# A change to a kernel

A Trainium2 kernel in raw Bass. Each change is traced through the code before it is run; then its result is given, and at the end why.

## The inputs

From the reference program:

~~~python
kernel_name = 'mk_early_fusion_d1_tok_img768_r4_32cb4b'
~~~

The reference program's inputs, by name, type and shape:

~~~text
x: float32 [64, 3, 224, 224]
txt: float32 [64, 32, 192]
L0_tok_W: float32 [192, 768]
L0_tok_b: float32 [192]
L0_tok_class_token: float32 [1, 192]
L0_tok_pos_embed: float32 [197, 192]
L0_attn_Wq: float32 [192, 768]
L0_attn_Wk: float32 [192, 768]
L0_attn_Wv: float32 [192, 384]
L0_attn_Wg: float32 [192, 384]
L0_attn_Wo: float32 [384, 192]
L0_attn_gn_weight: float32 [384]
L0_attn_gn_bias: float32 [384]
L0_ffn_gate_w: float32 [8, 192]
L0_ffn_gate_b: float32 [8]
L0_ffn_W1: float32 [8, 192, 192]
L0_ffn_B1: float32 [8, 192]
L0_ffn_W3: float32 [8, 192, 192]
L0_ffn_B3: float32 [8, 192]
L0_ffn_W2: float32 [8, 96, 192]
L0_ffn_B2: float32 [8, 192]
L0_ffn_Ws1: float32 [192, 192]
L0_ffn_Bs1: float32 [192]
L0_ffn_Ws3: float32 [192, 192]
L0_ffn_Bs3: float32 [192]
L0_ffn_Ws2: float32 [96, 192]
L0_ffn_Bs2: float32 [192]
~~~

## The kernel

This version passes the check below. Parts that the changes do not touch are left out, as marked.

~~~python
from contextlib import ExitStack
import concourse.bass as bass
from concourse import mybir
P = 128
F32 = mybir.dt.float32
F32R = mybir.dt.float32r
ALU = mybir.AluOpType
ACT = mybir.ActivationFunctionType
AX_X = mybir.AxisListType.X
IMAGES = 64
PAIRS = IMAGES // 2
D = 192
DB = D - P
PATCHES = 196
PDIM = 768
PCH = PDIM // P
TXT = 32
T = PATCHES + 1 + TXT
TT = 2 * T
SECOND = T - P
CH = 4
IMG_ROWS1 = P - TXT
H = 6
DQK = 128
DV = 64
HV = H * DV
HVC = HV // P
SC = T + (T - P)
E = 8
G = 4
I = 96
E1 = E + 1
HID = E1 * I
FC = -(-HID // P)
# ... lines 35 to 39 left out
LO_ROW = 32
W_V = 2 * H * DQK
W_G = W_V + HV
# ... lines 43 to 57 stand in the diff
    ctx = ExitStack()
    with ctx:
        def sb(name, shape, dt=F32):
            return ctx.enter_context(nc.sbuf_tensor(name, shape, dt))
        def sem(name):
            return ctx.enter_context(nc.semaphore(name))
# ... lines 64 to 70 stand in the diff
        b_13 = sb("b_13", [P, FC, 4])
        ident = sb("ident", [P, P])
        heads64 = sb("heads64", [P, P])
        rot_tab = sb("rot_tab", [P, 4, T])
        mask = sb("mask", [P, H, SC])
        sel = sb("sel", [P, FC, P], F32R)
# ... lines 77 to 89 stand in the diff
        hid2 = sb("hid2", [P, CH, D])
        outp = sb("outp", [P, CH, D])
# ... lines 92 to 95 left out
        mv2 = sb("mv2", [P, CH, 2])
        rstd2 = sb("rstd2", [P, CH])
# ... lines 98 to 107 stand in the diff
        prob = sb("prob", [P, 2, SC])
        rbn = sb("rbn", [P, 2 * HVC, 6])
        rmv = sb("rmv", [P, 2 * HVC, 2])
# ... lines 111 to 124 stand in the diff
            return qk[:, 4 * c, :]
        def gate(c):
            return qk[:, 4 * c + 1, :]
        psA = ctx.enter_context(nc.psum_tensor("psA", [P, 4, 512], F32))
        psF = ctx.enter_context(nc.psum_tensor("psF", [P, 4, 512], F32))
# ... lines 130 to 133 left out
        s_zero = sem("s_zero")
        s_set = sem("s_set")
        s_sel = sem("s_sel")
# ... lines 137 to 143 left out
        s_x1T = sem("s_x1T")
        s_x1hi = sem("s_x1hi")
# ... lines 146 to 152 left out
        s_gproj = sem("s_gproj")
# ... lines 154 to 166 left out
        s_res = sem("s_res")
        s_ln2 = sem("s_ln2")
        s_rstd2 = sem("s_rstd2")
        s_norm2 = sem("s_norm2")
        s_x2T = sem("s_x2T")
# ... lines 172 to 177 stand in the diff
        s_combhi = sem("s_combhi")
        s_comblo = sem("s_comblo")
        s_spread = sem("s_spread")
        s_weight = sem("s_weight")
        s_up = sem("s_up")
        s_up1 = sem("s_up1")
        s_prod = sem("s_prod")
# ... lines 185 to 187 left out
        s_glu = sem("s_glu")
        s_exout = sem("s_exout")
        s_down = sem("s_down")
        s_out = sem("s_out")
        s_store = sem("s_store")
        QKV = 2 * H + CH
        LN_OPS = 2 * CH + 1
        GN_OPS = 16
# ... lines 196 to 202 stand in the diff
            return not isinstance(p, int) or p > 0
        def body(steps, p):
            ahead = not isinstance(p, int) or p < PAIRS - 1
            def do(name, *args):
                if name in steps:
                    steps[name](*args)
            def ex(name, *args):
                if later(p):
                    do(name, p - 1, *args)
            def nxt(name):
# ... lines 213 to 247 stand in the diff
                    steps[name](0)
            body(steps, 0)
            body(steps, 1)
# ... lines 251 to 259 stand in the diff
        @block.sync
        def _(sp):
            n = [0]
            def const(dst, src):
                n[0] += 1
                sp.dma_start(dst, src).then_inc(s_const, 16)
            for i in range(2 * len(PIECES)):
                lo, hi = PIECES[i // 2]
# ... lines 268 to 299 left out
            def load(p):
                if later(p):
                    sp.wait_ge(s_tok, nth(1, p, -1))
                else:
                    sp.wait_ge(s_zero, 1)
                sp.dma_start(patch[:, :, 1:1 + PATCHES], a["patches"][bass.ds(p, 1), :, :, :].rearrange(
                    "a p c t -> (a p) c t")).then_inc(s_patch, 16)
            def embed_text(p):
                if later(p):
                    sp.wait_ge(s_hid2, nth(2, p, -1))
# ... lines 310 to 329 stand in the diff
            def project(p, n):
                if n < 2 * H:
                    pool.wait_ge(s_swap, 2 * nth(2 * H, p, n))
                    s = swap[:, n % 2, :].rearrange("p (b t) -> p b t", b=2)
                    k = 2 * (n % 2) + 1
                    nc.gpsimd.tensor_tensor(s, s, rot_tab[:, k:k + 1, :].to_broadcast([P, 2, T]),
# ... lines 336 to 340 left out
            def attn_scale(p):
                for c in range(HVC):
                    pool.wait_ge(s_scaled, nth(2 * HVC, p, 2 * c + 1))
# ... lines 344 to 362 stand in the diff
                lo, hi = PIECES[i // 2]
                dst = (wA_hi if i % 2 == 0 else wB_hi)[:, lo:hi]
                act.wait_ge(s_stage[i % 2], (16 if i % 2 == 0 else 32) * (i // 2 + 1))
# ... lines 366 to 372 stand in the diff
                if later(p):
                    act.wait_ge(s_gproj, nth(HVC, p, -1))
# ... lines 375 to 380 stand in the diff
                if n < 2 * H:
                    if n >= 2 or later(p):
                        act.wait_ge(s_rot, nth(2 * H, p, n - 2))
                    nc.scalar.activation(swap[0:64, n % 2, :], bank[64:P, 0:TT], ACT.Copy).then_inc(s_swap, 1)
                    nc.scalar.activation(swap[64:P, n % 2, :], bank[0:64, 0:TT], ACT.Copy).then_inc(s_swap, 1)
                else:
                    if n == 2 * H and later(p):
                        act.wait_ge(s_pv, nth(2 * H, p, -1))
                    nc.scalar.activation(val[:, n - 2 * H, :], bank[:, 0:HV], ACT.Copy).then_inc(s_val, 1)
            def mix(p, h):
                if h % 2 == 1:
                    c = h // 2
                    act.wait_ge(s_pv, nth(2 * H, p, 2 * h + 1))
                    nc.scalar.activation(ret(c), psA[:, 3 - c % 2, 0:TT], ACT.Copy).then_inc(s_ret, 1)
            def attn_gate(p):
                for c in range(HVC):
                    act.wait_ge(s_gproj, nth(HVC, p, c))
                    nc.scalar.activation(gate(c), psA[:, c, 0:TT], ACT.Tanh, scale=0.5).then_inc(s_tanh, 1)
            def split2(p):
# ... lines 400 to 409 stand in the diff
            def combine(p):
# ... lines 411 to 440 stand in the diff
                dve.wait_ge(s_whi, i + 1)
                if i % 2 == 0:
# ... lines 443 to 449 stand in the diff
            nc.vector.tensor_tensor(embed[:, 0, :], embed[:, 0, :], hid[:, 0, :], ALU.add).then_inc(s_set, 1)
            nc.vector.tensor_tensor(embed[0:IMG_ROWS1, 1, :], embed[0:IMG_ROWS1, 1, :], hid[0:IMG_ROWS1, 1, :],
                                    ALU.add).then_inc(s_set, 1)
# ... lines 453 to 459 stand in the diff
                dve.wait_ge(s_tok, nth(1, p, 0))
                nc.vector.tensor_tensor(hid4[:, :, 0, :], psA[:, 0:2, 0:D],
                                        embed[:, 0:1, :].to_broadcast([P, 2, D]), ALU.add).then_inc(s_hid, 1)
                nc.vector.tensor_tensor(hid4[0:IMG_ROWS1, :, 1, :], psA[0:IMG_ROWS1, 0:2, D:2 * D],
                                        embed[0:IMG_ROWS1, 1:2, :].to_broadcast([IMG_ROWS1, 2, D]),
                                        ALU.add).then_inc(s_hid, 1)
            def layer_norm(p, src, bn, mv, rstd, s_stat, s_rstd, s_done):
# ... lines 467 to 473 left out
                nc.vector.tensor_tensor(rstd[:, :], mv[:, :, 1], rstd[:, :], ALU.add).then_inc(s_stat, 1)
                dve.wait_ge(s_rstd, nth(1, p, 0))
                for c in range(CH):
                    nc.vector.tensor_scalar(normed[:, c, :], src[:, c, :], mv[:, c, 0:1], rstd[:, c:c + 1],
                                            ALU.subtract, ALU.mult).then_inc(s_done, 1)
# ... lines 479 to 511 stand in the diff
                        dve.wait_ge(s_wo, nth(2, p, -1))
                    k = 2 * (n % 2)
                    nc.vector.tensor_tensor(qk[:, n, :].rearrange("p (b t) -> p b t", b=2),
# ... lines 515 to 522 stand in the diff
                    dve.wait_ge(s_score, nth(2 * H, p, n))
                    if h > 0 or later(p):
                        dve.wait_ge(s_pv, nth(2 * H, p, n - 2))
                    nc.vector.tensor_tensor(prob[:, b, :], psA[:, b, 0:SC], mask[:, h, :], ALU.mult).then_inc(s_prob, 1)
            def mix(p, h):
# ... lines 528 to 532 left out
            def group_norm(p):
# ... lines 534 to 540 left out
                for i in range(2 * HVC):
                    last = nc.vector.bn_aggr(rmv[:, i, :], rbn[:, i, :])
# ... lines 543 to 557 left out
            def attn_scale(p):
# ... lines 559 to 581 left out
            def route(p):
# ... lines 583 to 589 left out
                def rank(values, n, ties, out):
# ... lines 591 to 594 left out
                    b_ = cmp_b[:, 0:CH * n * n]
# ... lines 596 to 598 left out
                    link(nc.vector.tensor_tensor(b4, other, own, ALU.is_equal))
                    link(nc.vector.tensor_tensor(by_row(b_, n * n), by_row(b_, n * n),
# ... lines 601 to 608 stand in the diff
                dve.wait_ge(s_exp, nth(1, p, 0))
                link(nc.vector.reduce_sum(few[:, 1, 0:CH], by_row(lg[:, 1, :], E), axis=AX_X))
                link(nc.vector.reciprocal(few[:, 2, 0:CH], few[:, 1, 0:CH]))
                link(nc.vector.tensor_tensor(by_row(lg[:, 2, :], E), by_row(lg[:, 1, :], E),
                                             few[:, 2, 0:CH, None].to_broadcast([P, CH, E]), ALU.mult))
                link(nc.vector.tensor_tensor(by_row(lg[:, 3, :], E), by_row(lg[:, 2, :], E),
# ... lines 615 to 621 left out
                rank(lg[:, 4, :], E, tie_e[:, :], lg[:, 0, :])
                if later(p):
                    dve.wait_ge(s_combT, nth(1, p, -1))
                nc.vector.scalar_tensor_tensor(comb[:, :, 0:E], by_row(lg[:, 0, :], E), 2.0, by_row(lg[:, 2, :], E),
                                               ALU.is_lt, ALU.mult).then_inc(s_top, 1)
# ... lines 627 to 648 stand in the diff
                dve.wait_ge(s_prod, nth(2 * FC, p, 2 * c + 1))
# ... lines 650 to 696 stand in the diff
                    pe.wait_ge(s_hid2, nth(2, p, -1))
                for b in range(2):
                    for k in range(2):
                        m, t0 = (P, 0) if k == 0 else (IMG_ROWS1, SECOND)
                        for c in range(PCH):
                            last = nc.tensor.matmul(psA[0:m, b, k * D:(k + 1) * D], patch[:, 2 * c + b, t0:t0 + m],
                                                    w_tok[:, c, :], start=(c == 0), stop=(c == PCH - 1))
                last.then_inc(s_tok, 1)
            def to_columns(bankA, bankB, s_done):
                for c in range(CH):
                    t = slice(row_col(c), row_col(c) + P)
                    last = nc.tensor.transpose(bankA[:, t], normed[:, c, 0:P], ident[:, :])
                last.then_inc(s_done, 1)
                for c in range(CH):
                    t = slice(row_col(c), row_col(c) + P)
                    last = nc.tensor.transpose(bankB[0:DB, t], normed[:, c, P:D], ident[:, :])
                last.then_inc(s_done, 1)
# ... lines 714 to 719 left out
            def project(p, n):
                bank = psA[:, n % 4, :]
# ... lines 722 to 724 left out
                elif n >= 4:
                    pe.wait_ge(s_swap, 2 * nth(2 * H, p, n - 4))
                    pe.wait_ge(s_cos, nth(2 * H, p, n - 4))
# ... lines 728 to 736 stand in the diff
                for b in range(2):
                    if h == 0:
                        pe.wait_ge(s_val, nth(CH, p, b))
                    else:
                        pe.wait_ge(s_prob, nth(2 * H, p, 2 * h - 2 + b))
                    t0 = b * T
# ... lines 743 to 746 left out
            def mix(p, h):
                c = h // 2
                bank = psA[:, 3 - c % 2, :]
                rows = slice(64 * (h % 2), 64 * (h % 2) + 64)
# ... lines 751 to 762 left out
            def group_norm(p):
                pe.wait_ge(s_ret, nth(HVC, p, HVC - 1))
                pe.wait_ge(s_gn, nth(GN_OPS, p, 8))
                nc.tensor.matmul(psA[:, 3, 0:4 * HVC], heads64[:, :], rmv[:, :, :].rearrange("p i s -> p (i s)"),
                                 start=True, stop=True).then_inc(s_gnsum, 1)
            def attn_gate(p):
# ... lines 769 to 775 stand in the diff
                    for k in range(2):
                        t0 = row_col(2 * b + k)
                        for c in range(HVC):
                            last = nc.tensor.matmul(psA[:, b, k * D:(k + 1) * D], ret(c)[:, t0:t0 + P], w_o[:, c, :],
                                                    start=(c == 0), stop=(c == HVC - 1))
                    last.then_inc(s_wo, 1)
# ... lines 782 to 839 stand in the diff
    pos = np.arange(T, dtype=np.float32)
    inv_freq = np.float32(1.0) / np.float32(10000.0) ** (np.arange(half, dtype=np.float32) / np.float32(half))
    angles = (inv_freq[:, None] * pos[None, :]).astype(np.float32).astype(np.float64)
    zeta = (np.arange(half, dtype=np.float64) + half) / DQK
    rot = np.zeros((P, 4, T), np.float32)
# ... lines 845 to 859 left out
    sel = np.zeros((P, FC * P), np.float32)
# ... lines 861 to 867 left out
def kernel(x, txt, L0_tok_W, L0_tok_b, L0_tok_class_token, L0_tok_pos_embed, L0_attn_Wq, L0_attn_Wk, L0_attn_Wv,
# ... lines 869 to 875 left out
    def f(v):
        return np.asarray(v)
    def experts(w, ws):
        return np.concatenate([f(w), f(ws)[None]]).transpose(1, 0, 2).reshape(D, HID, 2)
# ... lines 880 to 892 stand in the diff
    ps = 16
    patches = f(x).reshape(PAIRS, 2, 3, n, ps, n, ps).transpose(0, 2, 4, 6, 1, 3, 5)
    patches = patches.reshape(PAIRS, PCH, P, 2, PATCHES).transpose(0, 2, 1, 3, 4).reshape(PAIRS, P, PCH * 2, PATCHES)
# ... lines 896 to 918 left out
~~~

## The check

Each version is built for the chip and then run in the instruction-level simulator with its race detector on. The run must end, and the outputs must be finite and agree with the reference within bounds. A version can fail by a data race, a semaphore race, a deadlock, NaN or inf, wrong values, a read of memory that it has not written, or a refusal by the build. The simulator fills memory that was never written with NaN and refuses most reads of bytes that still belong to an earlier tile. The race detector takes semaphore waits and drains, with what follows from them, as order. Queue order serves between TensorE's matmuls and transposes, except in the row-tile case below; on another engine it does not order a compute instruction's write after an earlier compute instruction's read, whatever the distance. It also counts as data races, when nothing orders them, two engines on one PSUM bank and 32-partition quadrant, reads included; two matmuls from different row tiles of one tiling mode into one bank and quadrant; and two Pool instructions in which different Q7 cores both read or both write the same 16 partitions, the cores being counted from each operand's start partition. A wait on an engine's compute instruction covers its earlier compute instructions. Most reads of SBUF or PSUM bytes last written under another tensor's name are refused, padding included.

## Change 1, to the kernel above

~~~diff
--- before.py
+++ after.py
@@ -43,15 +43,20 @@
 W_F = W_G + HV
 def ffn_rows(c):
     return P if c < FC - 1 else LAST
-SPLIT = W_F + 4 * P
-W_R = SPLIT
-W_UP = SPLIT + E
-def ffn_col(c, part):
-    base = W_F if c == 0 else W_UP + (c - 1) * 4 * P
-    return base + part * ffn_rows(c)
-WCOLS = W_UP + 4 * (HID - P)
-UPC = WCOLS - W_UP
-PIECES = [(0, W_UP // 2), (W_UP // 2, W_UP), (W_UP, W_UP + UPC // 2), (W_UP + UPC // 2, WCOLS)]
+W_R = W_F
+W_UP = W_R + E
+WCOLS = W_UP + 4 * HID
+FFC = WCOLS - W_F
+PIECES = ([(i * W_F // 2, (i + 1) * W_F // 2) for i in range(2)]
+          + [(W_F + i * 1156, min(W_F + (i + 1) * 1156, WCOLS)) for i in range(3)])
+PIECE = max(b - a for a, b in PIECES)
+def up_col(c, part):
+    return W_UP + c * 4 * P + part * ffn_rows(c)
+ROUND = ([("logits",)] + [("up", 0, part) for part in range(4)] + [("route",)] + [("up", 1, part) for part in range(4)]
+         + [("combine",), ("spread", 0), ("spread", 1)]
+         + [x for c in range(2, FC) for x in [("up", c, part) for part in range(4)] + [("spread", c)]])
+def bank_of(*item):
+    return ROUND.index(item) % 4
 def row_col(c):
     return (c // 2) * T + (c % 2) * SECOND
 def fusion_kernel(nc, a):
@@ -64,7 +69,7 @@
         wA_hi = sb("wA_hi", [P, WCOLS], F32R)
         wA_lo = sb("wA_lo", [P, WCOLS], F32R)
         wB_hi = sb("wB_hi", [P, WCOLS], F32R)
-        wB_lo = sb("wB_lo", [P, UPC], F32R)
+        wB_lo = sb("wB_lo", [P, FFC], F32R)
         w_tok = sb("w_tok", [P, PCH, D])
         w_o = sb("w_o", [P, HVC, D])
         w_2 = sb("w_2", [P, FC, D])
@@ -77,13 +82,13 @@
         tie_g = sb("tie_g", [P, G * G])
         tie_e = sb("tie_e", [P, E * E])
         embed = sb("embed", [P, 2, D])
-        b_2f = sb("b_2f", [LO_ROW + E1, D])
         b_2hi = sb("b_2hi", [LO_ROW + E1, D], F32R)
         b_2lo = sb("b_2lo", [LO_ROW + E1, D], F32R)
         gate_b = sb("gate_b", [P, E])
         gn_w = sb("gn_w", [P, HVC])
         gn_b = sb("gn_b", [P, HVC])
         neg_half = sb("neg_half", [P, 2 * H])
+        zeros = sb("zeros", [P, 1, 1])
         patch = sb("patch", [P, PCH * 2, 1 + PATCHES])
         hid = sb("hid", [P, CH, D])
         normed = sb("normed", [P, CH, D])
@@ -98,10 +103,11 @@
         x1A_hi = sb("x1A_hi", [P, TT], F32R)
         x1A_lo = sb("x1A_lo", [P, TT], F32R)
         x1B = sb("x1B", [P, TT], F32R)
+        x1B_z = sb("x1B_z", [P, TT], F32R)
         x2A_hi = sb("x2A_hi", [P, TT], F32R)
         x2A_lo = sb("x2A_lo", [P, TT], F32R)
         x2B = sb("x2B", [P, TT], F32R)
-        x2B_up = sb("x2B_up", [P, TT], F32R)
+        x2B_z = sb("x2B_z", [P, TT], F32R)
         swap = sb("swap", [P, 2, TT])
         qk = sb("qk", [P, 2 * H, TT])
         val = sb("val", [P, CH, HV])
@@ -111,14 +117,15 @@
         gn = sb("gn", [P, 8, 2 * HVC])
         lg = sb("lg", [P, 5, CH * E])
         few = sb("few", [P, 6, CH * G])
-        cmp_a = sb("cmp_a", [P, CH * E * E])
-        cmp_b = sb("cmp_b", [P, CH * E * E])
+        flat = prob[:, :, :].rearrange("p b s -> p (b s)")
+        cmp_a, cmp_b = flat[:, 0:CH * E * E], flat[:, CH * E * E:2 * CH * E * E]
         comb = sb("comb", [P, CH, E1])
         combR = sb("combR", [64, TT], F32R)
         gT = sb("gT", [P, FC, TT])
         glu = sb("glu", [P, 2, 2, TT])
         th = sb("th", [P, TT])
-        stage = [gT[:, :, :].rearrange("p c t -> p (c t)")[:, i * (UPC // 2):(i + 1) * (UPC // 2)] for i in range(2)]
+        stage = [gT[:, :, :].rearrange("p c t -> p (c t)")[:, i * PIECE:(i + 1) * PIECE] for i in range(2)]
+        b_2f = prob[0:LO_ROW + E1, 0, 0:D]
         sel_in = qk[:, 0:2, :].rearrange("p a t -> p (a t)")[:, 0:FC * P]
         GN_IN, GN_MEAN, GN_SQ, GN_RSTD, GN_SCALE, GN_T, GN_SHIFT = range(7)
         def ret(c):
@@ -172,6 +179,8 @@
         s_x2hi = sem("s_x2hi")
         s_x2lo = sem("s_x2lo")
         s_logit = sem("s_logit")
+        s_lgcol = sem("s_lgcol")
+        s_lgrow = sem("s_lgrow")
         s_top = sem("s_top")
         s_exp = sem("s_exp")
         s_combT = sem("s_combT")
@@ -196,7 +205,7 @@
         TOP_OPS = 20
         CONSTS = 21
         SET_B2 = 1
-        SET_ALL = 7
+        SET_ALL = 10
         def nth(per_pair, p, k):
             return per_pair * p + (k + 1)
         def later(p):
@@ -213,35 +222,71 @@
                 if ahead:
                     do(name, p + 1)
             nxt("load")
-            ex("norm2")
-            for n in range(QKV):
-                do("project", p, n)
-                if n == 2:
-                    ex("split2")
-                if n == 4:
-                    ex("route")
-                if n == 8:
-                    ex("combine")
-                if n >= 9:
-                    ex("spread", n - 9)
-            for h in range(H + 1):
-                if h < H:
-                    do("score", p, h)
-                if h < 4:
-                    ex("expert", h)
-                if h > 0:
-                    do("mix", p, h - 1)
+            ex("logits")
+            ex("up", 0)
+            do("project", p, 0)
+            ex("act", 0)
+            do("project", p, 1)
+            ex("glu", 0)
+            ex("route")
+            do("project", p, 2)
+            do("project", p, 3)
+            ex("up", 1)
+            do("project", p, 4)
+            ex("act", 1)
+            do("project", p, 5)
+            ex("glu", 1)
+            ex("combine")
+            do("project", p, 6)
+            ex("spread", 0)
+            ex("spread", 1)
+            ex("weigh", 0)
+            ex("weigh", 1)
+            ex("residual")
+            for c, first, end in ((2, 7, 10), (3, 10, 13)):
+                do("project", p, first)
+                ex("up", c)
+                do("project", p, first + 1)
+                ex("spread", c)
+                ex("act", c)
+                do("project", p, first + 2)
+                ex("glu", c)
+                ex("weigh", c)
+            do("project", p, 13)
+            do("score", p, 0)
+            do("project", p, 14)
+            do("project", p, 15)
+            do("score", p, 1)
+            do("mix", p, 0)
+            for c, h in ((4, 2), (5, 4)):
+                ex("up", c)
+                do("score", p, h)
+                ex("spread", c)
+                ex("act", c)
+                do("mix", p, h - 1)
+                do("score", p, h + 1)
+                ex("glu", c)
+                ex("weigh", c)
+                do("mix", p, h)
+            do("mix", p, H - 1)
             do("group_norm", p)
             do("attn_gate", p)
-            ex("expert", 4)
+            ex("up", 6)
+            ex("spread", 6)
             do("attn_scale", p)
+            ex("act", 6)
             do("attn_out", p)
+            ex("glu", 6)
+            ex("weigh", 6)
+            ex("down", 0)
             nxt("embed")
-            ex("expert", 5)
+            do("norm2", p)
+            ex("finish", 0)
+            do("split2", p)
             nxt("norm1")
-            ex("expert", 6)
+            ex("down", 1)
+            ex("finish", 1)
             nxt("split1")
-            ex("down")
         def program(eng, steps):
             for name in ("load", "embed", "norm1", "split1"):
                 if name in steps:
@@ -251,9 +296,10 @@
             with eng.Fori(2, PAIRS - 1) as p:
                 body(steps, p)
             body(steps, PAIRS - 1)
-            for name, args in ([("norm2", ()), ("split2", ()), ("route", ()), ("combine", ())]
-                               + [("spread", (c,)) for c in range(FC)]
-                               + [("expert", (c,)) for c in range(FC)] + [("down", ())]):
+            for name, *args in ([("logits",), ("up", 0), ("act", 0), ("glu", 0), ("route",), ("up", 1), ("act", 1),
+                                 ("glu", 1), ("combine",), ("spread", 0), ("spread", 1), ("weigh", 0), ("weigh", 1), ("residual",)]
+                                + [(s, c) for c in range(2, FC) for s in ("up", "spread", "act", "glu", "weigh")]
+                                + [(s, b) for b in range(2) for s in ("down", "finish")]):
                 if name in steps:
                     steps[name](PAIRS - 1, *args)
         block = ctx.enter_context(nc.Block())
@@ -310,20 +356,20 @@
                 for b in range(2):
                     sp.dma_start(hid[IMG_ROWS1:P, 2 * b + 1, :], a["txt"][bass.ds(p * 2 + b, 1), :, :].rearrange(
                         "b t d -> (b t) d")).then_inc(s_txt, 16)
-            def down(p):
-                for b in range(2):
-                    sp.wait_ge(s_out, nth(2, p, b))
-                    img = a["out"][bass.ds(p * 2 + b, 1), :, :].rearrange("a t d -> (a t) d")
-                    sp.dma_start(img[0:P, :], outp[:, 2 * b, :]).then_inc(s_store, 16)
-                    sp.dma_start(img[P:T, :], outp[P - SECOND:P, 2 * b + 1, :]).then_inc(s_store, 16)
-            program(sp, {"load": load, "embed": embed_text, "down": down})
+            def finish(p, b):
+                sp.wait_ge(s_out, nth(2, p, b))
+                img = a["out"][bass.ds(p * 2 + b, 1), :, :].rearrange("a t d -> (a t) d")
+                sp.dma_start(img[0:P, :], outp[:, 2 * b, :]).then_inc(s_store, 16)
+                sp.dma_start(img[P:T, :], outp[P - SECOND:P, 2 * b + 1, :]).then_inc(s_store, 16)
+            program(sp, {"load": load, "embed": embed_text, "finish": finish})
             sp.wait_ge(s_store, 64 * PAIRS)
         @block.gpsimd
         def _(pool):
             nc.gpsimd.memset(patch[:, :, 0:1], 0.0).then_inc(s_zero, 1)
             nc.gpsimd.memset(comb[:, :, E:E1], 1.0).then_inc(s_zero, 1)
             nc.gpsimd.memset(neg_half[:, :], -0.5).then_inc(s_zero, 1)
-            pool.wait_ge(s_zero, 3)
+            nc.gpsimd.memset(zeros[:, :, :], 0.0).then_inc(s_zero, 1)
+            pool.wait_ge(s_zero, 4)
             def norm1(p):
                 pool.wait_ge(s_ln1, nth(LN_OPS, p, LN_OPS - 1))
                 nc.gpsimd.tensor_tensor(rstd1[:, :], rstd1[:, :], neg_half[:, 0:CH], ALU.pow).then_inc(s_rstd1, 1)
@@ -344,19 +390,21 @@
                     pool.wait_ge(s_gate, nth(HVC, p, c))
                     nc.gpsimd.tensor_tensor(ret(c), ret(c), gate(c), ALU.mult).then_inc(s_gated, 1)
             def norm2(p):
-                if later(p):
-                    pool.wait_ge(s_store, 64 * nth(1, p, -1))
                 pool.wait_ge(s_ln2, nth(LN_OPS, p, LN_OPS - 1))
                 nc.gpsimd.tensor_tensor(rstd2[:, :], rstd2[:, :], neg_half[:, 0:CH], ALU.pow).then_inc(s_rstd2, 1)
-                nc.gpsimd.tensor_copy(outp[:, :, :], hid2[:, :, :]).then_inc(s_res, 1)
-            def expert(p, c):
+            def residual(p):
+                if later(p):
+                    pool.wait_ge(s_store, 64 * nth(1, p, -1))
+                nc.gpsimd.tensor_tensor(outp[:, :, :], hid2[:, :, :], zeros[:, :, :].to_broadcast([P, CH, D]),
+                                        ALU.add).then_inc(s_res, 1)
+            def weigh(p, c):
                 r = ffn_rows(c)
                 pool.wait_ge(s_glu, nth(FC, p, c))
                 pool.wait_ge(s_weight, nth(FC, p, c))
                 nc.gpsimd.tensor_tensor(gT[0:r, c, :], gT[0:r, c, :], glu[0:r, c % 2, 1, :],
                                         ALU.mult).then_inc(s_exout, 1)
             program(pool, {"norm1": norm1, "project": project, "group_norm": group_norm,
-                           "attn_scale": attn_scale, "norm2": norm2, "expert": expert})
+                           "attn_scale": attn_scale, "norm2": norm2, "residual": residual, "weigh": weigh})
         @block.scalar
         def _(act):
             for i in range(2 * len(PIECES)):
@@ -366,7 +414,7 @@
                 nc.scalar.activation(dst, stage[i % 2][:, 0:hi - lo], ACT.Copy).then_inc(s_whi, 1)
             act.wait_ge(s_const, 16 * CONSTS)
             act.wait_ge(s_set, SET_B2)
-            nc.scalar.activation(b_2hi[:, :], b_2f[:, :], ACT.Copy).then_inc(s_sel, 1)
+            nc.scalar.activation(b_2hi[:, :], b_2f, ACT.Copy).then_inc(s_sel, 1)
             nc.scalar.activation(sel[:, :, :].rearrange("p c r -> p (c r)"), sel_in, ACT.Copy).then_inc(s_sel, 1)
             def split1(p):
                 act.wait_ge(s_x1T, nth(2, p, 0))
@@ -375,6 +423,7 @@
                 nc.scalar.activation(x1A_hi[:, :], psA[:, 2, 0:TT], ACT.Copy).then_inc(s_x1hi, 1)
                 act.wait_ge(s_x1T, nth(2, p, 1))
                 nc.scalar.activation(x1B[0:DB, :], psA[0:DB, 3, 0:TT], ACT.Copy).then_inc(s_x1hi, 1)
+                nc.scalar.activation(x1B_z[0:DB, :], psA[0:DB, 3, 0:TT], ACT.Copy).then_inc(s_x1hi, 1)
             def project(p, n):
                 bank = psA[:, n % 4, :]
                 act.wait_ge(s_proj, nth(QKV, p, n))
@@ -400,10 +449,15 @@
                 act.wait_ge(s_x2T, nth(2, p, 0))
                 if later(p):
                     act.wait_ge(s_up, nth(4 * FC, p, -1))
-                nc.scalar.activation(x2A_hi[:, :], psF[:, 0, 0:TT], ACT.Copy).then_inc(s_x2hi, 1)
+                nc.scalar.activation(x2A_hi[:, :], psF[:, 2, 0:TT], ACT.Copy).then_inc(s_x2hi, 1)
                 act.wait_ge(s_x2T, nth(2, p, 1))
-                nc.scalar.activation(x2B[0:DB, :], psF[0:DB, 1, 0:TT], ACT.Copy).then_inc(s_x2hi, 1)
-                nc.scalar.activation(x2B_up[DB:P, :], psF[0:DB, 1, 0:TT], ACT.Copy).then_inc(s_x2hi, 1)
+                nc.scalar.activation(x2B[0:DB, :], psF[0:DB, 3, 0:TT], ACT.Copy).then_inc(s_x2hi, 1)
+                nc.scalar.activation(x2B_z[DB:P, :], psF[0:DB, 3, 0:TT], ACT.Copy).then_inc(s_x2hi, 1)
+            def logits(p):
+                act.wait_ge(s_logit, nth(1, p, 0))
+                if later(p):
+                    act.wait_ge(s_glu, nth(FC, p, -1))
+                nc.scalar.activation(th[0:E, :], psF[0:E, bank_of("logits"), 0:TT], ACT.Copy).then_inc(s_lgcol, 1)
             def route(p):
                 act.wait_ge(s_top, nth(TOP_OPS, p, 1))
                 nc.scalar.activation(lg[:, 1, :], lg[:, 0, :], ACT.Exp).then_inc(s_exp, 1)
@@ -411,30 +465,33 @@
                 act.wait_ge(s_combT, nth(1, p, 0))
                 if later(p):
                     act.wait_ge(s_down, nth(2, p, -1))
-                nc.scalar.activation(combR[0:E1, :], psF[0:E1, 3, 0:TT], ACT.Copy).then_inc(s_combhi, 1)
+                nc.scalar.activation(combR[0:E1, :], psF[0:E1, bank_of("combine"), 0:TT], ACT.Copy).then_inc(s_combhi, 1)
             def spread(p, c):
                 r = ffn_rows(c)
                 act.wait_ge(s_spread, nth(FC, p, c))
-                nc.scalar.activation(gT[0:r, c, :], psF[0:r, c % 4, 0:TT], ACT.Copy).then_inc(s_weight, 1)
-            def expert(p, c):
+                nc.scalar.activation(gT[0:r, c, :], psF[0:r, bank_of("spread", c), 0:TT], ACT.Copy).then_inc(s_weight, 1)
+            def act_(p, c):
                 r = ffn_rows(c)
                 if c >= 2 or later(p):
                     act.wait_ge(s_exout, nth(FC, p, c - 2))
                 for part in range(2):
                     act.wait_ge(s_up, nth(4 * FC, p, 4 * c + part))
-                    nc.scalar.activation(glu[0:r, c % 2, part, :], psF[0:r, part, 0:TT], ACT.Identity,
+                    nc.scalar.activation(glu[0:r, c % 2, part, :], psF[0:r, bank_of("up", c, part), 0:TT], ACT.Identity,
                                          bias=b_13[0:r, c, part:part + 1]).then_inc(s_up1, 1)
+                if c == 0:
+                    act.wait_ge(s_lgrow, nth(1, p, 0))
                 act.wait_ge(s_clip, nth(2 * FC, p, 2 * c))
                 if c >= 1 or later(p):
                     act.wait_ge(s_glu, nth(FC, p, c - 1))
                 nc.scalar.activation(th[0:r, :], glu[0:r, c % 2, 0, :], ACT.Tanh, scale=ALPHA / 2).then_inc(s_sig, 1)
             program(act, {"split1": split1, "project": project, "mix": mix, "attn_gate": attn_gate,
-                          "split2": split2, "route": route, "combine": combine, "spread": spread,
-                          "expert": expert})
+                          "split2": split2, "logits": logits, "route": route, "combine": combine,
+                          "spread": spread, "act": act_})
         @block.vector
         def _(dve):
-            nc.vector.memset(b_2f[:, :], 0.0).then_inc(s_set, 1)
-            nc.vector.memset(combR[:, :].bitcast(mybir.dt.uint32), 0).then_inc(s_set, 1)
+            nc.vector.memset(b_2f, 0.0).then_inc(s_set, 1)
+            for rows in (combR[:, :], x1B_z[DB:P, :], x2B_z[0:DB, :], wB_lo[0:DB, W_F:FFC]):
+                nc.vector.memset(rows.bitcast(mybir.dt.uint32), 0).then_inc(s_set, 1)
             for i in range(2 * len(PIECES)):
                 lo, hi = PIECES[i // 2]
                 st = stage[i % 2][:, 0:hi - lo]
@@ -443,7 +500,7 @@
                     nc.vector.tensor_tensor(wA_lo[:, lo:hi], st, wA_hi[:, lo:hi].bitcast(F32),
                                             ALU.subtract).then_inc(s_wlo, 1)
                 else:
-                    r, off = (0, 0) if hi <= W_UP else (DB, W_UP)
+                    r, off = (0, 0) if hi <= W_F else (DB, W_F)
                     nc.vector.tensor_tensor(wB_lo[r:r + DB, lo - off:hi - off], st[r:r + DB, :],
                                             wB_hi[r:r + DB, lo:hi].bitcast(F32), ALU.subtract).then_inc(s_wlo, 1)
             dve.wait_ge(s_const, 16 * CONSTS)
@@ -453,7 +510,7 @@
             nc.vector.tensor_scalar(gn_w[:, :], gn[:, GN_IN, 0:HVC], 0.5, None, ALU.mult).then_inc(s_set, 1)
             nc.vector.tensor_scalar(gn_b[:, :], gn[:, GN_IN, HVC:2 * HVC], 0.5, None, ALU.mult).then_inc(s_set, 1)
             dve.wait_ge(s_sel, 1)
-            nc.vector.tensor_tensor(b_2lo[:, :], b_2f[:, :], b_2hi[:, :].bitcast(F32), ALU.subtract).then_inc(s_set, 1)
+            nc.vector.tensor_tensor(b_2lo[:, :], b_2f, b_2hi[:, :].bitcast(F32), ALU.subtract).then_inc(s_set, 1)
             dve.wait_ge(s_set, SET_ALL)
             hid4 = hid[:, :, :].rearrange("p (b k) d -> p b k d", k=2)
             def embed_image(p):
@@ -479,33 +536,34 @@
             def norm1(p):
                 dve.wait_ge(s_hid, nth(2, p, 1))
                 dve.wait_ge(s_txt, 32 * nth(1, p, 0))
-                if not isinstance(p, int) or p > 1:
-                    dve.wait_ge(s_x2T, nth(2, p - 2, 1))
+                if later(p):
+                    dve.wait_ge(s_x2T, nth(2, p, -1))
                 layer_norm(p, hid, bn1, mv1, rstd1, s_ln1, s_rstd1, s_norm1)
             def norm2(p):
-                if not isinstance(p, int) or p < PAIRS - 1:
-                    dve.wait_ge(s_x1T, nth(2, p + 1, 1))
+                dve.wait_ge(s_x1T, nth(2, p, 1))
                 dve.wait_ge(s_hid2, nth(2, p, 1))
                 layer_norm(p, hid2, bn2, mv2, rstd2, s_ln2, s_rstd2, s_norm2)
             def split1(p):
-                dve.wait_ge(s_x1hi, nth(2, p, 0))
+                dve.wait_ge(s_x1hi, nth(3, p, 0))
                 nc.vector.tensor_tensor(x1A_lo[:, :], psA[:, 2, 0:TT], x1A_hi[:, :].bitcast(F32),
                                         ALU.subtract).then_inc(s_x1lo, 1)
-                dve.wait_ge(s_x1hi, nth(2, p, 1))
+                dve.wait_ge(s_x1hi, nth(3, p, 2))
                 nc.vector.tensor_tensor(x1B[DB:P, :], psA[0:DB, 3, 0:TT], x1B[0:DB, :].bitcast(F32),
                                         ALU.subtract).then_inc(s_x1lo, 1)
             def split2(p):
                 dve.wait_ge(s_x2hi, nth(3, p, 0))
-                nc.vector.tensor_tensor(x2A_lo[:, :], psF[:, 0, 0:TT], x2A_hi[:, :].bitcast(F32),
+                nc.vector.tensor_tensor(x2A_lo[:, :], psF[:, 2, 0:TT], x2A_hi[:, :].bitcast(F32),
                                         ALU.subtract).then_inc(s_x2lo, 1)
                 dve.wait_ge(s_x2hi, nth(3, p, 2))
-                nc.vector.tensor_tensor(x2B[DB:P, :], psF[0:DB, 1, 0:TT], x2B[0:DB, :].bitcast(F32),
+                nc.vector.tensor_tensor(x2B[DB:P, :], psF[0:DB, 3, 0:TT], x2B[0:DB, :].bitcast(F32),
                                         ALU.subtract).then_inc(s_x2lo, 1)
             def add_sin(p, n):
                 dve.wait_ge(s_cos, nth(2 * H, p, n))
                 dve.wait_ge(s_sin, nth(2 * H, p, n))
                 nc.vector.tensor_tensor(qk[:, n, :], qk[:, n, :], swap[:, n % 2, :], ALU.add).then_inc(s_rot, 1)
             def project(p, n):
+                if 1 <= n <= 2 * H:
+                    add_sin(p, n - 1)
                 if n < 2 * H:
                     dve.wait_ge(s_swap, 2 * nth(2 * H, p, n))
                     if n == 0 and later(p):
@@ -515,8 +573,6 @@
                                             psA[:, n % 4, 0:TT].rearrange("p (b t) -> p b t", b=2),
                                             rot_tab[:, k:k + 1, :].to_broadcast([P, 2, T]),
                                             ALU.mult).then_inc(s_cos, 1)
-                if 1 <= n <= 2 * H:
-                    add_sin(p, n - 1)
             def score(p, h):
                 for b in range(2):
                     n = 2 * h + b
@@ -601,8 +657,8 @@
                                                  ties[:, None, :].to_broadcast([P, CH, n * n]), ALU.mult))
                     link(nc.vector.tensor_tensor(a_, a_, b_, ALU.add))
                     link(nc.vector.reduce_sum(out, a_.rearrange("p (i j) -> p i j", j=n), axis=AX_X))
-                logits = psF[:, 2, 0:CH * E]
-                dve.wait_ge(s_logit, nth(1, p, 0))
+                logits = psF[:, bank_of("route"), 0:CH * E]
+                dve.wait_ge(s_lgrow, nth(1, p, 0))
                 link(nc.vector.reduce_max(few[:, 0, 0:CH], by_row(logits, E), axis=AX_X))
                 link(nc.vector.tensor_tensor(by_row(lg[:, 0, :], E), by_row(logits, E),
                                              few[:, 0, 0:CH, None].to_broadcast([P, CH, E]), ALU.subtract))
@@ -627,22 +683,23 @@
                 assert k[0] + 1 == TOP_OPS, k[0]
             def combine(p):
                 dve.wait_ge(s_combhi, nth(1, p, 0))
-                nc.vector.tensor_tensor(combR[LO_ROW:LO_ROW + E1, :], psF[0:E1, 3, 0:TT],
+                nc.vector.tensor_tensor(combR[LO_ROW:LO_ROW + E1, :], psF[0:E1, bank_of("combine"), 0:TT],
                                         combR[0:E1, :].bitcast(F32), ALU.subtract).then_inc(s_comblo, 1)
-            def expert_glu(p, c):
+            def glu_(p, c):
                 r = ffn_rows(c)
                 odd = glu[0:r, c % 2, 1, :]
                 dve.wait_ge(s_sig, nth(FC, p, c))
                 dve.wait_ge(s_lin, nth(FC, p, c))
                 nc.vector.scalar_tensor_tensor(odd, th[0:r, :], 1.0, odd, ALU.add, ALU.mult).then_inc(s_glu, 1)
-            def expert(p, c):
+            def act_(p, c):
                 r = ffn_rows(c)
                 even, odd = glu[0:r, c % 2, 0, :], glu[0:r, c % 2, 1, :]
                 for part in range(2):
                     x = glu[0:r, c % 2, part, :]
                     dve.wait_ge(s_up, nth(4 * FC, p, 4 * c + 2 + part))
                     dve.wait_ge(s_up1, nth(2 * FC, p, 2 * c + part))
-                    nc.vector.scalar_tensor_tensor(x, psF[0:r, 2 + part, 0:TT], b_13[0:r, c, 2 + part:3 + part], x,
+                    nc.vector.scalar_tensor_tensor(x, psF[0:r, bank_of("up", c, 2 + part), 0:TT],
+                                                   b_13[0:r, c, 2 + part:3 + part], x,
                                                    ALU.add, ALU.mult).then_inc(s_prod, 1)
                 dve.wait_ge(s_prod, nth(2 * FC, p, 2 * c))
                 nc.vector.tensor_scalar(even, even, LIMIT, None, ALU.min).then_inc(s_clip, 1)
@@ -650,47 +707,40 @@
                 nc.vector.tensor_scalar(odd, odd, LIMIT, -LIMIT, ALU.min, ALU.max).then_inc(s_clip, 1)
                 dve.wait_ge(s_clip, nth(2 * FC, p, 2 * c + 1))
                 nc.vector.scalar_tensor_tensor(odd, odd, 1.0, even, ALU.add, ALU.mult).then_inc(s_lin, 1)
-                expert_glu(p, c)
-            def down(p):
-                for b in range(2):
-                    dve.wait_ge(s_down, nth(2, p, b))
-                    if b == 0:
-                        dve.wait_ge(s_res, nth(1, p, 0))
-                    rows = outp[:, 2 * b:2 * b + 2, :]
-                    nc.vector.tensor_tensor(rows, psF[:, b, 0:2 * D].rearrange("p (k d) -> p k d", k=2), rows,
-                                            ALU.add).then_inc(s_out, 1)
+            def finish(p, b):
+                dve.wait_ge(s_down, nth(2, p, b))
+                if b == 0:
+                    dve.wait_ge(s_res, nth(1, p, 0))
+                rows = outp[:, 2 * b:2 * b + 2, :]
+                nc.vector.tensor_tensor(rows, psF[:, b, 0:2 * D].rearrange("p (k d) -> p k d", k=2), rows,
+                                        ALU.add).then_inc(s_out, 1)
             program(dve, {"embed": embed_image, "norm1": norm1, "split1": split1, "project": project,
                           "score": score, "mix": mix, "group_norm": group_norm, "attn_gate": attn_gate,
                           "attn_scale": attn_scale, "attn_out": attn_out, "norm2": norm2, "split2": split2,
-                          "route": route, "combine": combine, "expert": expert, "down": down})
+                          "route": route, "combine": combine, "act": act_, "glu": glu_, "finish": finish})
         @block.tensor
         def _(pe):
             pe.wait_ge(s_const, 16 * CONSTS)
-            pe.wait_ge(s_zero, 3)
+            pe.wait_ge(s_zero, 4)
             pe.wait_ge(s_wlo, 2 * len(PIECES))
             pe.wait_ge(s_set, SET_ALL)
             pe.wait_ge(s_sel, 2)
-            def low_b(w0, w1):
-                if w0 < W_UP:
-                    return wB_lo[0:DB, w0:w1], slice(0, DB)
-                return wB_lo[DB:P, w0 - W_UP:w1 - W_UP], slice(DB, P)
-            def weights_by_tokens(out, w0, m, xA_hi, xA_lo, xB, xB_up):
+            def weights_by_tokens(out, w0, m, xA_hi, xA_lo, xB, xB_z):
                 w = slice(w0, w0 + m)
-                wlo, rows = low_b(w0, w0 + m)
-                xlo = (xB if rows.start == 0 else xB_up)[rows, :]
+                lo = slice(w0, w0 + m) if w0 < W_F else slice(w0 - W_F, w0 - W_F + m)
                 nc.tensor.matmul(out, wA_hi[:, w], xA_hi[:, :], start=True, stop=False)
                 nc.tensor.matmul(out, wA_lo[:, w], xA_hi[:, :], start=False, stop=False)
                 nc.tensor.matmul(out, wA_hi[:, w], xA_lo[:, :], start=False, stop=False)
                 nc.tensor.matmul(out, wB_hi[:, w], xB[:, :], start=False, stop=False)
-                return nc.tensor.matmul(out, wlo, xlo, start=False, stop=True)
-            def tokens_by_weights(out, c, w0, m, xA_hi, xA_lo, xB):
+                return nc.tensor.matmul(out, wB_lo[:, lo], xB_z[:, :], start=False, stop=True)
+            def tokens_by_weights(out, c, w0, m, xA_hi, xA_lo, xB, xB_z):
                 w = slice(w0, w0 + m)
                 t = slice(row_col(c), row_col(c) + P)
                 nc.tensor.matmul(out, xA_hi[:, t], wA_hi[:, w], start=True, stop=False)
                 nc.tensor.matmul(out, xA_hi[:, t], wA_lo[:, w], start=False, stop=False)
                 nc.tensor.matmul(out, xA_lo[:, t], wA_hi[:, w], start=False, stop=False)
                 nc.tensor.matmul(out, xB[:, t], wB_hi[:, w], start=False, stop=False)
-                return nc.tensor.matmul(out, xB[0:DB, t], wB_lo[0:DB, w], start=False, stop=True)
+                return nc.tensor.matmul(out, xB_z[:, t], wB_lo[:, w], start=False, stop=True)
             def embed_(p):
                 pe.wait_ge(s_patch, 16 * nth(1, p, 0))
                 if later(p):
@@ -728,9 +778,9 @@
                 if n < 2 * H:
                     head, k = n // 2, n % 2
                     w0 = k * H * DQK + head * DQK
-                    last = weights_by_tokens(bank[:, 0:TT], w0, P, x1A_hi, x1A_lo, x1B, None)
+                    last = weights_by_tokens(bank[:, 0:TT], w0, P, x1A_hi, x1A_lo, x1B, x1B_z)
                 else:
-                    last = tokens_by_weights(bank[:, 0:HV], n - 2 * H, W_V, HV, x1A_hi, x1A_lo, x1B)
+                    last = tokens_by_weights(bank[:, 0:HV], n - 2 * H, W_V, HV, x1A_hi, x1A_lo, x1B, x1B_z)
                 last.then_inc(s_proj, 1)
             def score(p, h):
                 pe.wait_ge(s_rot, nth(2 * H, p, 2 * h + 1))
@@ -769,7 +819,7 @@
                 for c in range(HVC):
                     if c < 2:
                         pe.wait_ge(s_prob, nth(2 * H, p, 2 * H - 2 + c))
-                    weights_by_tokens(psA[:, c, 0:TT], W_G + c * P, P, x1A_hi, x1A_lo, x1B, None).then_inc(s_gproj, 1)
+                    weights_by_tokens(psA[:, c, 0:TT], W_G + c * P, P, x1A_hi, x1A_lo, x1B, x1B_z).then_inc(s_gproj, 1)
             def attn_out(p):
                 pe.wait_ge(s_gated, nth(HVC, p, HVC - 1))
                 for b in range(2):
@@ -782,58 +832,83 @@
             def split2(p):
                 pe.wait_ge(s_norm2, nth(CH, p, CH - 1))
                 if later(p):
-                    pe.wait_ge(s_out, nth(2, p, -1))
-                to_columns(psF[:, 0, :], psF[:, 1, :], s_x2T)
+                    pe.wait_ge(s_exout, nth(FC, p, -1))
+                to_columns(psF[:, 2, :], psF[:, 3, :], s_x2T)
+            def bank_for(p, *item):
+                i = ROUND.index(item)
+                if i < 2:
+                    if later(p):
+                        pe.wait_ge(s_out, nth(2, p, -2 + i))
+                elif i == 2:
+                    pe.wait_ge(s_x2lo, nth(2, p, 0))
+                elif i == 3:
+                    pe.wait_ge(s_x2lo, nth(2, p, 1))
+                else:
+                    kind, *at = ROUND[i - 4]
+                    if kind == "logits":
+                        pe.wait_ge(s_lgcol, nth(1, p, 0))
+                    elif kind == "route":
+                        pe.wait_ge(s_top, nth(TOP_OPS, p, 1))
+                    elif kind == "combine":
+                        pe.wait_ge(s_comblo, nth(1, p, 0))
+                    elif kind == "spread":
+                        pe.wait_ge(s_weight, nth(FC, p, at[0]))
+                    elif at[1] < 2:
+                        pe.wait_ge(s_up1, nth(2 * FC, p, 2 * at[0] + at[1]))
+                    else:
+                        pe.wait_ge(s_prod, nth(2 * FC, p, 2 * at[0] + at[1] - 2))
+                return psF[:, i % 4, :]
+            def logits(p):
+                pe.wait_ge(s_x2lo, nth(2, p, 1))
+                bank = bank_for(p, "logits")
+                weights_by_tokens(bank[0:E, 0:TT], W_R, E, x2A_hi, x2A_lo, x2B, x2B_z).then_inc(s_logit, 1)
             def route(p):
-                pe.wait_ge(s_x2lo, nth(2, p, 1))
+                bank = bank_for(p, "route")
+                pe.wait_ge(s_lgcol, nth(1, p, 0))
                 for c in range(CH):
-                    last = tokens_by_weights(psF[:, 2, c * E:(c + 1) * E], c, W_R, E, x2A_hi, x2A_lo, x2B)
-                last.then_inc(s_logit, 1)
+                    last = nc.tensor.matmul(bank[:, c * E:(c + 1) * E], th[0:E, row_col(c):row_col(c) + P],
+                                            ident[0:E, 0:E], start=True, stop=True)
+                last.then_inc(s_lgrow, 1)
             def combine(p):
+                bank = bank_for(p, "combine")
                 pe.wait_ge(s_top, nth(TOP_OPS, p, TOP_OPS - 1))
                 for c in range(CH):
-                    last = nc.tensor.transpose(psF[0:E1, 3, row_col(c):row_col(c) + P], comb[:, c, :], ident[:, :])
+                    last = nc.tensor.transpose(bank[0:E1, row_col(c):row_col(c) + P], comb[:, c, :], ident[:, :])
                 last.then_inc(s_combT, 1)
             def spread(p, c):
                 r = ffn_rows(c)
+                bank = bank_for(p, "spread", c)
                 if c == 0:
                     pe.wait_ge(s_comblo, nth(1, p, 0))
-                    pe.wait_ge(s_x2hi, nth(3, p, 2))
-                elif c >= 4:
-                    pe.wait_ge(s_weight, nth(FC, p, c - 4))
-                nc.tensor.matmul(psF[0:r, c % 4, 0:TT], sel[0:LO_ROW + E1, c, 0:r], combR[0:LO_ROW + E1, :],
+                nc.tensor.matmul(bank[0:r, 0:TT], sel[0:LO_ROW + E1, c, 0:r], combR[0:LO_ROW + E1, :],
                                  start=True, stop=True).then_inc(s_spread, 1)
-            def expert(p, c):
+            def up(p, c):
                 r = ffn_rows(c)
                 for part in range(4):
-                    if c == 0:
-                        pe.wait_ge(s_weight, nth(FC, p, FC - 1)) if part == 0 else None
-                    elif part < 2:
-                        pe.wait_ge(s_up1, nth(2 * FC, p, 2 * (c - 1) + part))
-                    else:
-                        pe.wait_ge(s_prod, nth(2 * FC, p, 2 * (c - 1) + part - 2))
-                    weights_by_tokens(psF[0:r, part, 0:TT], ffn_col(c, part), r, x2A_hi, x2A_lo, x2B,
-                                      x2B_up).then_inc(s_up, 1)
-            def down(p):
-                for b in range(2):
-                    pe.wait_ge(s_up1, nth(2 * FC, p, 2 * FC - 2 + b))
-                    for k in range(2):
-                        t0 = row_col(2 * b + k)
-                        out = psF[:, b, k * D:(k + 1) * D]
-                        cw = combR[0:LO_ROW + E1, t0:t0 + P]
-                        nc.tensor.matmul(out, cw, b_2hi[:, :], start=True, stop=False)
-                        nc.tensor.matmul(out, cw, b_2lo[:, :], start=False, stop=False)
-                        for c in range(FC):
-                            r = ffn_rows(c)
-                            if b == 0 and k == 0:
-                                pe.wait_ge(s_exout, nth(FC, p, c))
-                            last = nc.tensor.matmul(out, gT[0:r, c, t0:t0 + P], w_2[0:r, c, :],
-                                                    start=False, stop=(c == FC - 1))
-                    last.then_inc(s_down, 1)
+                    bank = bank_for(p, "up", c, part)
+                    weights_by_tokens(bank[0:r, 0:TT], up_col(c, part), r, x2A_hi, x2A_lo, x2B,
+                                      x2B_z).then_inc(s_up, 1)
+            def down(p, b):
+                for k in range(2):
+                    t0 = row_col(2 * b + k)
+                    out = psF[:, b, k * D:(k + 1) * D]
+                    cw = combR[0:LO_ROW + E1, t0:t0 + P]
+                    if b == 0 and k == 0:
+                        pe.wait_ge(s_weight, nth(FC, p, FC - 1))
+                        pe.wait_ge(s_prod, nth(2 * FC, p, 2 * FC - 1))
+                    nc.tensor.matmul(out, cw, b_2hi[:, :], start=True, stop=False)
+                    nc.tensor.matmul(out, cw, b_2lo[:, :], start=False, stop=False)
+                    for c in range(FC):
+                        r = ffn_rows(c)
+                        if b == 0 and k == 0:
+                            pe.wait_ge(s_exout, nth(FC, p, c))
+                        last = nc.tensor.matmul(out, gT[0:r, c, t0:t0 + P], w_2[0:r, c, :],
+                                                start=False, stop=(c == FC - 1))
+                last.then_inc(s_down, 1)
             program(pe, {"embed": embed_, "split1": split1, "project": project, "score": score, "mix": mix,
                          "group_norm": group_norm, "attn_gate": attn_gate, "attn_out": attn_out,
-                         "split2": split2, "route": route, "combine": combine, "spread": spread,
-                         "expert": expert, "down": down})
+                         "split2": split2, "logits": logits, "route": route, "combine": combine,
+                         "spread": spread, "up": up, "down": down})
 def _tables():
     import numpy as np
     half = DQK // 2
@@ -880,13 +955,11 @@
     up1, up3 = experts(L0_ffn_W1, L0_ffn_Ws1), experts(L0_ffn_W3, L0_ffn_Ws3)
     bias1 = np.concatenate([f(L0_ffn_B1), f(L0_ffn_Bs1)[None]]).reshape(HID, 2)
     bias3 = np.concatenate([f(L0_ffn_B3), f(L0_ffn_Bs3)[None]]).reshape(HID, 2)
-    cols = [f(L0_attn_Wq), f(L0_attn_Wk), f(L0_attn_Wv), f(L0_attn_Wg)]
+    cols = [f(L0_attn_Wq), f(L0_attn_Wk), f(L0_attn_Wv), f(L0_attn_Wg), f(L0_ffn_gate_w).T]
     b_13 = np.zeros((P, FC, 4), np.float32)
     for c in range(FC):
         r = slice(c * P, c * P + ffn_rows(c))
         cols += [up1[:, r, 0], up1[:, r, 1], up3[:, r, 0], up3[:, r, 1]]
-        if c == 0:
-            cols.append(f(L0_ffn_gate_w).T)
         b_13[0:ffn_rows(c), c, 0:2] = bias1[r]
         b_13[0:ffn_rows(c), c, 2:4] = bias3[r]
     n = 14
~~~

### Trace

1. The diff, in order.
- Columns: `W_R = W_F`, `WCOLS = W_UP + 4 * HID`, five `PIECES`, `PIECE`, `up_col`, and the list `ROUND` with `bank_of`.
- Buffers: wider `wB_lo`; `x1B_z`, `x2B_z` (for `x2B_up`) and `zeros` are new; `cmp_a`, `cmp_b` and `b_2f` become views of `prob`; `stage` is resized.
- Semaphores `s_lgcol` and `s_lgrow`; `SET_ALL` 7 to 10.
- `body` and the tail: a new interleaving, with norm2/split2 moved into their own pair and "expert" split into up/act/glu/weigh.
- SP: `finish` replaces `down`. Pool: `zeros` memset, `residual`, `weigh`.
- ACT: third `s_x1hi` increment, split2 from psF banks 2 and 3, `logits`, `act_`.
- DVE: four memsets, changed norm waits, `add_sin` first in project, `finish`.
- PE: full-row low matmuls, `bank_for`, logits by transposing matmul, `up`, `down(p, b)`.
- Host: gate weights moved ahead of the up columns.

2. Columns. HID = 864, FC = 7, last chunk 96 rows, W_F = 2304, W_UP = 2312, WCOLS = 5768, FFC = 3464. The pieces are 0–1152, 1152–2304, 2304–3460, 3460–4616 and 4616–5768. PIECE = 1156, and two stages take 2312 of gT's 7·458 = 3206 columns. The host order Wq, Wk, Wv, Wg, gate, up agrees with `W_R` and `up_col`. This closes.

3. Does every byte that the widened low matmul reads get written? Rows 0–63 of `wB_lo` get columns 0–2303 from pieces 0 and 1, and 2304–3463 from the memset `wB_lo[0:DB, W_F:FFC]`. Rows 64–127 get all 3464 columns from pieces 2 to 4. `x1B_z[DB:P]` and `x2B_z[0:DB]` are zeroed, and the other halves are ACT copies. So the unwanted half multiplies zero. Setup increments are 1 + 4 + 2 + 2 + 1 = 10, equal to `SET_ALL`, and the `b_2f` memset is still the first, as `SET_B2` needs.

4. Can the views of `prob` collide? `cmp_a` and `cmp_b` take columns 0–511 of 660. Route of pair p-1 follows DVE's attn_out, and PE signals `s_wo` after its last mix matmul, so the PE reads are over. Scores of p come after DVE's combine, which waits `s_combhi`, itself behind `s_combT` and the last `s_top`. `b_2f` is read before `dve.wait_ge(s_set, SET_ALL)` and by ACT before `s_sel`. No gap is found.

5. `th` as the logit buffer: ACT's `logits` waits the previous `s_glu`, PE's route waits `s_lgcol`, and `act_` with c = 0 waits `s_lgrow` before Tanh overwrites it. Does that wait block? PE's route is at index 5 of ROUND and waits `s_up1` of up 0 part 0, which ACT increments before it reaches the `s_lgrow` wait. It does not block.

6. ROUND written out: 0 logits; 1–4 up 0; 5 route; 6–9 up 1; 10 combine; 11 spread 0; 12 spread 1; 13–16 up 2; 17 spread 2; 18–21 up 3; 22 spread 3; and so on to 33–36 up 6; 37 spread 6. PE's order in `body` matches it. From index 4 on, each item waits for the reader of the item four places earlier.
- Index 6 waits up 0 part 1, index 9 waits `s_top` op 1, index 10 waits `s_up1` of up 1 part 0: all are reached by ACT and DVE in time, since act 1 stands before combine.
- Index 11 waits up 1 part 1 and index 12 waits up 1 part 2: act 1 is already issued. These close.
- Index 13 waits up 1 part 3 and 14 waits `s_comblo`: earlier on DVE; 15 and 16 wait `s_weight` of spreads 0 and 1: earlier on ACT. These close.

7. Index 17, spread 2. `ROUND[13]` is `("up", 2, 0)`, so `bank_for` runs `pe.wait_ge(s_up1, nth(2 * FC, p, 2 * at[0] + at[1]))`, which for pair 0 is nth(14, 0, 4) = 5. Who makes the fifth increment? Only ACT's `act_` increments `s_up1`; chunks 0 and 1 give four, and the fifth is chunk 2, part 0.

8. Where is that on ACT? In `body`:
`ex("up", c)`, `do("project", p, first + 1)`, `ex("spread", c)`, `ex("act", c)`.
ACT has steps for both spread and act, so its queue holds spread 2 ahead of act 2. ACT's spread begins with `act.wait_ge(s_spread, nth(FC, p, c))`, that is 3 for pair 0, c = 2. `s_spread` is incremented only by PE's spread matmul, which stands behind the wait for `s_up1` ≥ 5.

9. Could ACT pass the wait? The Trainium skill (PSUM page, engine vs sequencer instructions) describes the ScalarE queue as strict FIFO; the wait on ACT's stream holds everything after it. Could PE pass its wait? Its sequencer too holds the spread matmul behind the wait, and the only reordering the skill's TensorE page gives is LDWEIGHTS pulled ahead, with matmuls in program order. So PE waits for ACT's act 2, ACT's act 2 is behind ACT's spread 2, and that waits for PE's spread 2: a cycle.

10. Is the cycle cut by a path that avoids it? Body 0 skips `ex`, as `later(0)` is false, so the first meeting is in body 1 with pair 0. Nothing else touches `s_up1` (4 at that moment) or `s_spread` (2). Every schedule reaches it. Spread 3 to 6 have the same shape: indices 22, 27, 32, 37 wait for up c part 0, and the tail lists spread before act as well.

11. Remaining places, briefly.
- `glu` buffer 0 at c = 0: the `s_exout` wait gives 7p−1, short of chunk 6 of the prior pair, but up 0 part 0 waits the prior `s_out`, which follows `down` and its `s_exout` waits. Closed.
- `normed`: norm2 waits `s_x1T` of p, norm1 waits `s_x2T` of p−1, in alternation. Closed.
- `residual`: waits `s_store`; Pool runs it before its later project steps, whose `s_sin` DVE awaits before attn_out rewrites `hid2`. Closed.
- split2 into banks 2 and 3 waits the last `s_exout`; those banks last held up 6 parts 3 and 2 (indices 36 and 35, 36 % 4 = 0 and 35 % 4 = 3) and index 34 (bank 2). Index 34 is up 6 part 1 and 35 is part 2, both read before glu 6. Closed.
- Space: per partition +1832 (`x1B_z`) + 2080 (`wB_lo`) + 4 − 768 − 2048 = +1100 bytes; the full total cannot be formed from the printed lines.

12. Weighing: buffers, counts and values hold as far as printed; no build refusal shows. The certain fault is the cycle between PE's `bank_for(p, "spread", 2)` and ACT's spread 2 before act 2, met in the second body on any schedule. The forecast is that the run stops there, with PE and ACT waiting on each other.

Verdict before the run: it deadlocks (chance of passing: 3 in 100).

### Result

The version deadlocked.

~~~text
DeadlockException: Deadlock detected!
simulate(): machine quiescent with 10 timeline(s) still parked — deadlock:
  Core 0: ACT waits for PE, PE waits for ACT.
  The program has branches, so an instruction said to be still to come may never run.
  Core 0: ACT is stuck at I-720 (Activation, kernel.py:472): s_spread (Sem153) is 2 and must be >= 3. PE I-3533 (Matmult, kernel.py:883) would add 1, but PE is stuck at it; 25 more instructions would add to it.
  Core 0: PE is stuck at I-3533 (Matmult, kernel.py:883): s_up1 (Sem156) is 4 and must be >= 5. ACT I-723 (Activation, kernel.py:479) would add 1, but comes 2 instructions after I-720, where ACT is stuck; 51 more instructions would add to it.
  Core 0: PL is stuck at I-264 (TensorTensor, kernel.py:381): s_swap (Sem119) is 42 and must be >= 44. ACT I-731 (Activation, kernel.py:433) would add 1, but comes 7 instructions after I-720, where ACT is stuck; 53 more instructions would add to it.
  Core 0: DVE is stuck at I-1749 (TensorScalarPtr, kernel.py:701): s_up1 (Sem156) is 4 and must be >= 5. ACT I-723 (Activation, kernel.py:479) would add 1, but comes 2 instructions after I-720, where ACT is stuck; 51 more instructions would add to it.
  Core 0: SP is stuc
~~~

## Trying a fix

Steps 7 to 10 found it: PE's Matmult I-3533 is spread 2, held by s_up1 4 of 5; ACT's I-720 is the spread 2 copy, held by s_spread 2 of 3, ahead of I-723 in act 2. Pool and DVE wait behind. ACT needs act before spread for chunks 2 to 6.

~~~diff
--- before.py
+++ after.py
@@ -248,6 +248,6 @@
                 ex("up", c)
                 do("project", p, first + 1)
+                ex("act", c)
                 ex("spread", c)
-                ex("act", c)
                 do("project", p, first + 2)
                 ex("glu", c)
@@ -262,6 +262,6 @@
                 ex("up", c)
                 do("score", p, h)
+                ex("act", c)
                 ex("spread", c)
-                ex("act", c)
                 do("mix", p, h - 1)
                 do("score", p, h + 1)
@@ -273,7 +273,7 @@
             do("attn_gate", p)
             ex("up", 6)
-            ex("spread", 6)
             do("attn_scale", p)
             ex("act", 6)
+            ex("spread", 6)
             do("attn_out", p)
             ex("glu", 6)
@@ -299,5 +299,5 @@
             for name, *args in ([("logits",), ("up", 0), ("act", 0), ("glu", 0), ("route",), ("up", 1), ("act", 1),
                                  ("glu", 1), ("combine",), ("spread", 0), ("spread", 1), ("weigh", 0), ("weigh", 1), ("residual",)]
-                                + [(s, c) for c in range(2, FC) for s in ("up", "spread", "act", "glu", "weigh")]
+                                + [(s, c) for c in range(2, FC) for s in ("up", "act", "spread", "glu", "weigh")]
                                 + [(s, b) for b in range(2) for s in ("down", "finish")]):
                 if name in steps:
~~~

ACT now copies up c part 0 before it awaits s_spread, so PE's spread c can issue. The Tanh in act c needs DVE's act c, which may await the mix behind that spread; PE can reach it. PE, DVE and Pool keep their own orders, and counts and space stay. Most of the risk is a race or wrong value in code that the stop hid, or a wait in left-out lines. Chance of passing: 83 in 100.

The patched version passed the check.

The passing run confirms that the reordered steps end with right values and no race reported; the patched version was not run on a chip. The patch cures the fault and keeps the change. ACT's spread copy now also waits for the Tanh of `act_`, so for DVE's `s_clip`. No further place needs mending: chunks 0 and 1 already had act first. The four edits were run only together, so none is proven alone.

## Why change 1 failed

The deciding rule is queue order: a wait holds all later work of its engine, so a release that stands behind it cannot free the producer that the wait needs. The message shows it by placing the releasing instruction after the stuck one. The skill's strict FIFO for ScalarE and in-order matmuls say a chip would hang too (not run).

Before the change every spread stood ahead of expert 0. Spread 0 waited for `s_comblo` and `s_x2hi`, and from c = 4 on spread c waited for `s_weight` of spread c-4, an earlier ACT step. No spread needed an up reader.

The trace in hindsight. The forecast was right, and by the real cause: steps 7 to 10 decided it, and Pool's `s_swap` of 42 (24 + 18, nine projects into the second body) confirms step 10's place. The patched version passed with the order of those steps changed on ACT alone.

Step 11 is false at "those banks last held up 6 parts 3 and 2": by `bank_of`, items 34 and 35 fall on banks 2 and 3, so up 6 parts 1 and 2; part 3 is item 36 on bank 0. Its conclusion stands, since the last `s_exout` follows every up 6 reader.

The first run bears out step 5's answer: ACT had gone on to spread 2, so the `s_lgrow` wait was passed. Step 11 on `residual` leans on left-out Pool lines for `s_sin`; the pass reports no race there.

To carry over. When a ring of PSUM banks makes a producer wait for the reader of an item several places back, check on each reading engine that the release stands ahead of every wait that needs the new item or a later one of that producer, directly or through another engine.
